# A change to a kernel

A Trainium2 kernel in raw Bass. Each change is traced through the code before it is run; then its result is given, and at the end why.

## The inputs

From the reference program:

~~~python
kernel_name = 'mk_seq_preln_d1_jaxref_r8_b6d8a0'
~~~

The reference program's inputs, by name, type and shape:

~~~text
L0_attn_x: float32 [16, 512, 128]
L0_attn_wq: float32 [128, 128]
L0_attn_wk: float32 [128, 128]
L0_attn_wv: float32 [128, 128]
L0_attn_wo: float32 [128, 128]
L0_ffn_wqkv: float32 [2, 128, 1536]
L0_ffn_q_scale: float32 [2, 64]
L0_ffn_k_scale: float32 [2, 64]
L0_ffn_wo: float32 [2, 512, 128]
L0_ffn_ln_g: float32 [2, 128]
L0_ffn_ln_b: float32 [2, 128]
L0_ffn_w1: float32 [2, 128, 682]
L0_ffn_b1: float32 [2, 682]
L0_ffn_w2: float32 [2, 341, 128]
L0_ffn_b2: float32 [2, 128]
~~~

## The kernel

This version passes the check below. Parts that the changes do not touch are left out, as marked.

~~~python
from contextlib import ExitStack
import numpy as np
import concourse.bass as bass
from concourse import mybir
ALU = mybir.AluOpType
ACT = mybir.ActivationFunctionType
AX = mybir.AxisListType
F32 = mybir.dt.float32
BF16 = mybir.dt.bfloat16
P = 128
B, S, D = 16, 512, 128
NT = S // P
LANES = 2
PAIRS = B // LANES
EPS = 1e-5
H1, E1 = 16, 8
VW = E1 + 1
SPLIT = 3
# ... lines 19 to 23 left out
L = 2
H2, E2, WIN = 8, 64, 64
INNER = H2 * E2
PAIR2 = H2 // 2
KEYS = WIN + P
UNITS = NT * PAIR2
HID = int(D * 4 * 2 / 3)
# ... lines 31 to 36 stand in the diff
        self.n, self.uses = n, uses
    def at(self, i, k=1, use=0):
        return i * (self.uses * self.n) + use * self.n + k
class Landed:
    def __init__(self, nc, ctx, name, n=1):
        self.sem = ctx.enter_context(nc.semaphore(name))
        self.n = n
    def before(self, i):
        return i * (16 * self.n)
    def now(self, i):
        return i * (16 * self.n) + 16 * self.n
class Chain:
    def __init__(self, nc, ctx, name, per_pair):
        self.sem = ctx.enter_context(nc.semaphore(name))
        self.per_pair, self.count = per_pair, 0
    def mark(self, ins):
        ins.then_inc(self.sem, 1)
        self.count += 1
        return self.count
    def wait(self, eng, i, mark):
        eng.wait_ge(self.sem, i * self.per_pair + mark)
    def link(self, eng, i, ins):
        self.wait(eng, i, self.mark(ins))
def build(nc, t, out):
    with ExitStack() as ctx:
        def sb(name, shape, dt=F32):
            return ctx.enter_context(nc.sbuf_tensor(name, shape, dt))
        def signal(name, n=1, uses=1):
            return Signal(nc, ctx, name, n, uses)
        def landed(name, n=1):
            return [Landed(nc, ctx, f"{name}{z}", n) for z in range(LANES)]
# ... lines 68 to 75 left out
        cos1 = sb("cos1", [P, S])
        sin1 = sb("sin1", [P, S])
        w1st = sb("w1st", [P, 6, P])
# ... lines 79 to 87 left out
        nhalf = sb("nhalf", [P, 2 * H2])
        X = [sb(f"X{z}", [P, NT, D]) for z in range(LANES)]
        Z = [sb(f"Z{z}", [P, NT, D]) for z in range(LANES)]
# ... lines 91 to 99 stand in the diff
        rec1 = [sb(f"rec1{z}", [P, NT, 4]) for z in range(LANES)]
# ... lines 101 to 106 stand in the diff
        QT = [sb(f"QT{z}", [P, 2, PAIR2, P]) for z in range(LANES)]
        VPB = [sb(f"VPB{z}", [P, 3, PAIR2, P]) for z in range(LANES)]
# ... lines 109 to 114 left out
        arr = [sb(f"arr{z}", [P, 8192]) for z in range(LANES)]
        QA = [a[:, 0:4096].bitcast(BF16).rearrange("p (h s) -> p h s", h=H1) for a in arr]
# ... lines 117 to 119 left out
        RS = [a[:, 2048:3072].rearrange("p (w c) -> p w c", w=2) for a in arr]
        QR = [a[:, 3072:4096].rearrange("p (w c) -> p w c", w=2) for a in arr]
        PR = [a[:, 4096:4864].rearrange("p (b h c) -> p b h c", b=2, h=2) for a in arr]
        PM = [a[:, 6144:6656].rearrange("p (b c) -> p b c", b=2) for a in arr]
# ... lines 124 to 137 stand in the diff
        parts_dram = [nc.dram_tensor(f"parts{z}", (2, SPLIT * E1, H1 * S), BF16, kind="Internal").ap()
                      for z in range(LANES)]
        consts = ctx.enter_context(nc.semaphore("consts"))
# ... lines 141 to 152 stand in the diff
        rope_sum = signal("rope_sum", n=2)
        part_hi = signal("part_hi", n=2)
        part_res = signal("part_res", n=2)
        part_mid = signal("part_mid", n=2)
        parts = signal("parts", n=2)
        stored = [landed("stored_q"), landed("stored_k")]
        laid = landed("laid", 2 * SPLIT + 1)
# ... lines 160 to 172 left out
        x1_ready = signal("x1_ready")
# ... lines 174 to 200 left out
        z_acc = signal("z_acc", n=NT, uses=L)
# ... lines 202 to 210 left out
        y_out = landed("y_out")
# ... lines 212 to 215 left out
        def _(sp):
# ... lines 217 to 227 left out
            ):
                sp.dma_start(dst, src).then_inc(consts, 16)
            for l in range(L):
                for c, (c0, w) in enumerate(CH):
                    sp.dma_start(w2[0:w, l, c, :], t["w2"][l, c0:c0 + w, :]).then_inc(consts, 16)
                sp.dma_start(rot[:, l, :, :, :], t["rot"]).then_inc(consts, 16)
# ... lines 234 to 253 stand in the diff
                                src = parts_dram[z][0, a * E1:(a + 1) * E1, :]
                                src = src.rearrange("(o p) c -> o p c", o=1).to_broadcast([SPLIT, E1, H1 * S])
                                dst = QA[z][r0:r0 + SPLIT * E1, :, :]
                            else:
                                src = parts_dram[z][1]
# ... lines 259 to 269 stand in the diff
                    sp.dma_start(out[batch].rearrange("(t p) d -> p t d", p=P),
# ... lines 271 to 276 stand in the diff
            pe.wait_ge(made, N_MADE)
            def turn(dst, src, n=NT):
# ... lines 279 to 304 stand in the diff
                        for r in range(NT):
                            qt = NT - 1 - r
# ... lines 307 to 309 left out
                            last = pe.matmul(region[z][:, c0 + w - P:c0 + w], identb[:, :], causal[:, :],
                                             start=False, stop=True)
                        last.then_inc(scored.sem[z], 1)
                for z in range(LANES):
# ... lines 314 to 318 left out
                    last.then_inc(nm_tr.sem[z], 1)
# ... lines 320 to 341 left out
                for h in range(H1):
                    for z in range(LANES):
                        if h == 0:
                            pe.wait_ge(maxed.sem[z], maxed.at(i, H1))
                            pe.wait_ge(nm_laid[z].sem, nm_laid[z].now(i))
                        else:
                            pe.wait_ge(exped.sem[z], exped.at(i, h))
                        for kt in range(NT):
# ... lines 350 to 352 left out
                            last = pe.matmul(region[z][:, c0:c0 + P], identb[:, :], causal_t[:, :],
                                             start=False, stop=True)
                        last.then_inc(scored_t.sem[z], 1)
# ... lines 356 to 361 left out
                for z in range(LANES):
                    pe.wait_ge(mg_ready.sem[z], mg_ready.at(i, 4))
# ... lines 364 to 370 stand in the diff
                    last.then_inc(wo_done.sem[z], 1)
                def project_qk(l, tt):
                    for z in range(LANES):
# ... lines 374 to 378 left out
                        for n in range(2):
                            mm = pe.matmul(bank[z][n], ZT[z][:, tt * P:(tt + 1) * P],
                                           wqkv[:, l, n * INNER:(n + 1) * INNER], start=True, stop=True)
                        mm.then_inc(qk_done.sem[z], 1)
# ... lines 383 to 430 left out
                def attend(l, u):
                    tt, j = u // PAIR2, u % PAIR2
                    for z in range(LANES):
# ... lines 434 to 441 left out
                        if tt:
                            mm = pe.matmul(dst, VPB[z][:, (tt - 1) % 3, j, :], PT[z][:, u % 2, 2 * P:3 * P],
                                           start=False, stop=True)
                        mm.then_inc(pv2.sem[z], 1)
                def merge(l, tt):
                    for z in range(LANES):
                        pe.wait_ge(ot_ready.sem[z], ot_ready.at(i, PAIR2 * (tt + 1), l))
                        if tt + 2 < NT:
                            pe.wait_ge(rot_done.sem[z], rot_done.at(i, tt + 3, l))
                        for j in range(PAIR2):
                            mm = pe.matmul(bank[z][1][:, 0:D], OT[z][:, j, :], wo2[:, l, j, :],
                                           start=(j == 0), stop=(j == PAIR2 - 1))
                        mm.then_inc(wo2_done.sem[z], 1)
# ... lines 455 to 461 stand in the diff
                    project_qk(l, 0)
                    project_v(l, 0)
                    turn_q(l, 0)
                    turn_k(l, 0)
                    for tt in range(NT):
                        for k in range(PAIR2):
# ... lines 468 to 475 left out
                            if k == 2 and tt < NT - 1:
                                project_v(l, tt + 1)
# ... lines 478 to 489 stand in the diff
                        pe.matmul(bank[z][2][:, 0:NT * 64], shift[:, :], Z[z][:, :, 64:128], start=True, stop=True)
# ... lines 491 to 500 stand in the diff
                    for z in range(LANES):
                        for c, (c0, w) in enumerate(CH):
# ... lines 503 to 506 left out
                    for z in range(LANES):
                        pe.wait_ge(hid.sem[z], hid.at(i, 3, l))
                        for tt in range(NT):
                            for c, (c0, w) in enumerate(CH):
                                mm = pe.matmul(bank[z][3][:, tt * P:(tt + 1) * P], G[z][0:w, c, tt * P:(tt + 1) * P],
                                               w2[0:w, l, c, :], start=(c == 0), stop=(c == 2))
                        mm.then_inc(down_mm.sem[z], 1)
        @block.vector
        def _(v):
            v.wait_ge(consts, 16 * (N_CONST + L * 8))
            for l in range(L):
                for n in range(4):
                    m = v.tensor_tensor(rot[:, l, n, :, :], rot[:, l, n, :, :],
                                        scl[:, l, n:n + 1, :].to_broadcast([P, NT, E2]), ALU.mult)
            m.then_inc(tables, 1)
# ... lines 522 to 582 stand in the diff
                        for r in range(NT):
                            c0, w = SEG[r]
                            ins = v.tensor_reduce(nmax[z][:, NT - 1 - r, h:h + 1], region[z][:, c0:c0 + w], AX.X,
                                                  ALU.max, negate=True)
                        ins.then_inc(maxed.sem[z], 1)
                for z in range(LANES):
# ... lines 589 to 593 left out
                    v.tensor_tensor(nparts[z][:, :, 2 * H1:3 * H1], nres[z][:, :, :], nparts[z][:, :, 1 * H1:2 * H1],
                                    ALU.subtract).then_inc(nm_parts.sem[z], 1)
                for g in range(4):
                    for z in range(LANES):
# ... lines 598 to 600 left out
                        for half in range(2):
                            c = (2 * half + 2 * z) % 4
                            dst = MG[z][:, :, (4 * g + 2 * half) * E1:(4 * g + 2 * half + 2) * E1]
                            ins = v.tensor_tensor(dst.rearrange("p t (c e) -> p t c e", c=2),
                                                  heads[:, :, c:c + 2, 0:E1],
                                                  rec1[z][:, :, c:c + 2].unsqueeze(3).to_broadcast([P, NT, 2, E1]),
# ... lines 607 to 620 stand in the diff
                            v.wait_ge(qk_done.sem[z], qk_done.at(i, tt + 1, l))
# ... lines 622 to 629 left out
                        for s in range(2):
                            o, n = 32 * s, 32 * (1 - s)
                            ins = v.tensor_tensor(
                                ds[:, :, o:o + 32], src[:, :, n:n + 32],
                                rot[:, l, 2 * w + 1, tt:tt + 1, o:o + 32].to_broadcast([P, H2, 32]), ALU.mult)
                        ins.then_inc((rot_done if w else q_rot).sem[z], 1)
# ... lines 636 to 678 left out
                def add_heads(l, tt):
                    for z in range(LANES):
                        v.wait_ge(wo2_done.sem[z], wo2_done.at(i, tt + 1, l))
                        v.tensor_tensor(Z[z][:, tt, :], bank[z][1][:, 0:D], Z[z][:, tt, :],
                                        ALU.add).then_inc(z_acc.sem[z], 1)
                for l in range(L):
# ... lines 685 to 690 left out
                    for tt in range(NT):
                        for k in range(PAIR2):
# ... lines 693 to 702 left out
                            if tt >= 1 and k == 2:
# ... lines 704 to 716 stand in the diff
                            v.wait_ge(gelu.sem[z], gelu.at(i, c + 1, l))
                            v.scalar_tensor_tensor(out=G[z][0:w, c, :], in0=bank[z][c][0:w, :],
                                                   scalar=b1[0:w, l, 0, c:c + 1], in1=G[z][0:w, c, :],
                                                   op0=ALU.add, op1=ALU.mult).then_inc(hid.sem[z], 1)
                    for z in range(LANES):
                        v.wait_ge(down_mm.sem[z], down_mm.at(i, 1, l))
                        v.wait_ge(z_b2.sem[z], z_b2.at(i, 1, l))
                        zf = Z[z][:, :, :].rearrange("p t d -> p (t d)")
                        v.tensor_tensor(zf, bank[z][3], zf, ALU.add).then_inc(z_out.sem[z], 1)
# ... lines 726 to 754 stand in the diff
                def evacuate(g):
                    for z in range(LANES):
                        a.wait_ge(pv_done.sem[z], pv_done.at(i, 2 * g + 2))
                        a.copy(U[z], bank[z][3]).then_inc(u_ready.sem[z], 1)
                for h in range(H1):
# ... lines 760 to 764 left out
                                     scale=SCALE1).then_inc(exped.sem[z], 1)
# ... lines 766 to 772 stand in the diff
                        if tt:
# ... lines 774 to 777 left out
                def v_over(l, tt):
                    for z in range(LANES):
                        a.wait_ge(v_done.sem[z], v_done.at(i, tt + 1, l))
                        if tt > 1:
                            a.wait_ge(pv2.sem[z], pv2.at(i, (tt - 1) * PAIR2, l))
# ... lines 783 to 785 left out
                        a.copy(VPB[z][0:64, tt % 3, :, 0:64], last64[:, :, 0, :]).then_inc(v2_ready.sem[z], 1)
                def k_over(l, tt):
                    for z in range(LANES):
                        a.wait_ge(k_tr.sem[z], k_tr.at(i, tt + 1, l))
                        a.copy(KT[z][:, :, WIN + tt * P:WIN + (tt + 1) * P],
                               bank[z][0].rearrange("p (j q) -> p j q", j=PAIR2)).then_inc(kt_ready.sem[z], 1)
# ... lines 792 to 816 left out
                for l in range(L):
                    for z in range(LANES):
                        a.wait_ge(zt_tr.sem[z], zt_tr.at(i, 1, l))
                        a.copy(ZT[z][0:64, :], bank[z][0][0:64, :])
                        a.copy(ZT[z][64:128, 1:S], bank[z][0][64:128, 0:S - 1]).then_inc(zt_ready.sem[z], 1)
# ... lines 822 to 824 left out
                    for tt in range(NT):
                        for k in range(PAIR2):
# ... lines 827 to 832 left out
                            if tt < NT - 1:
                                if k == 0:
                                    squares(l, tt + 1)
                                if k == 2:
# ... lines 837 to 847 stand in the diff
                        for c, (c0, w) in enumerate(CH):
                            a.wait_ge(gate_mm.sem[z], gate_mm.at(i, c + 1, l))
                            a.activation(G[z][0:w, c, :], bank[z][1 + c][0:w, :], ACT.Gelu,
                                         bias=b1[0:w, l, 1, c:c + 1]).then_inc(gelu.sem[z], 1)
        @block.gpsimd
        def _(g):
            for z in range(LANES):
                g.memset(XN[z][:, 0, 0:1], 0.0).then_inc(y_out[z].sem, 1)
# ... lines 856 to 858 left out
                g.memset(QT[z][:, :, :, :], 0.0).then_inc(made, 1)
# ... lines 860 to 873 stand in the diff
                            g.wait_ge(q_rot.sem[z], q_rot.at(i, tt + 1, l))
                            if tt:
                                g.wait_ge(q_tr.sem[z], q_tr.at(i, tt, l))
                            g.tensor_tensor(QR[z][:, 0, :], RC[z][:, 0, :], RS[z][:, 0, :], ALU.add).then_inc(q_ready.sem[z], 1)
# ... lines 878 to 880 left out
                        for z in range(LANES):
                            g.wait_ge(ss_ready.sem[z], ss_ready.at(i, tt + 1, l))
                            if tt > 1:
                                g.wait_ge(exp2.sem[z], exp2.at(i, (tt - 1) * PAIR2, l))
                            g.tensor_tensor(inv[z][:, tt % 2, :], ss[z][:, :], nhalf[:, :], ALU.pow).then_inc(inv_ready.sem[z], 1)
# ... lines 886 to 888 left out
                            g.tensor_tensor(QR[z][:, 1, :].rearrange("p (h e) -> p h e", h=H2),
# ... lines 890 to 899 stand in the diff
    f = np.float32
    bf = mybir.dt.np(BF16)
    q, k = np.arange(P)[:, None], np.arange(P)[None, :]
# ... lines 903 to 928 left out
def kernel(**inputs):
# ... lines 930 to 936 left out
    swapped = np.roll(np.arange(E2), E2 // 2)
    b1 = np.zeros((P, L, 2, 3), a["f_b1"].dtype)
    for c, (c0, w) in enumerate(CH):
# ... lines 940 to 946 stand in the diff
        "lgb": np.stack([a["f_ln_g"].T, a["f_ln_b"].T], axis=2),
        "scl": np.stack([a["f_q_scale"], a["f_q_scale"][:, swapped], a["f_k_scale"], a["f_k_scale"][:, swapped]], axis=1),
# ... lines 949 to 957 left out
~~~

## The check

Each version is built for the chip and then run in the instruction-level simulator with its race detector on. The run must end, and the outputs must be finite and agree with the reference within bounds. A version can fail by a data race, a semaphore race, a deadlock, NaN or inf, wrong values, a read of memory that it has not written, or a refusal by the build. The simulator fills memory that was never written with NaN and refuses most reads of bytes that still belong to an earlier tile.

## Change 1, to the kernel above

~~~diff
--- before.py
+++ after.py
@@ -31,6 +31,11 @@
 CH = [(0, 128), (128, 128), (256, HID - 256)]
 NEG = -3.0e38
 DVE_ORDER = 174
+class Next:
+    def __init__(self, i):
+        self.i = i
+    def __mul__(self, n):
+        return self.i * n + n
 class Signal:
     def __init__(self, nc, ctx, name, n=1, uses=1):
         self.sem = [ctx.enter_context(nc.semaphore(f"{name}_{z}")) for z in range(LANES)]
@@ -91,9 +96,13 @@
         XN = [sb(f"XN{z}", [P, NT, D]) for z in range(LANES)]
         ZT = [sb(f"ZT{z}", [P, S]) for z in range(LANES)]
         stats = [sb(f"stats{z}", [P, NT, 12]) for z in range(LANES)]
+        stats_next = [sb(f"stats_next{z}", [P, NT, 12]) for z in range(LANES)]
         mv = [sb(f"mv{z}", [P, NT, 2]) for z in range(LANES)]
+        mv_next = [sb(f"mv_next{z}", [P, NT, 2]) for z in range(LANES)]
         veps = [sb(f"veps{z}", [P, NT]) for z in range(LANES)]
+        veps_next = [sb(f"veps_next{z}", [P, NT]) for z in range(LANES)]
         rstd = [sb(f"rstd{z}", [P, NT]) for z in range(LANES)]
+        rstd_next = [sb(f"rstd_next{z}", [P, NT]) for z in range(LANES)]
         nmax = [sb(f"nmax{z}", [P, NT, H1]) for z in range(LANES)]
         nres = [sb(f"nres{z}", [P, NT, H1]) for z in range(LANES)]
         nparts = [sb(f"nparts{z}", [P, NT, P], BF16) for z in range(LANES)]
@@ -101,6 +110,7 @@
         V1 = [sb(f"V1{z}", [P, NT, H1 * VW + 32 - VW]) for z in range(LANES)]
         mix = [sb(f"mix{z}", [P, 1536]) for z in range(LANES)]
         qkp = [m[:, :].bitcast(BF16).rearrange("p (w a s) -> p w a s", w=2, a=SPLIT) for m in mix]
+        X_next = [m[:, 0:512].rearrange("p (t d) -> p t d", t=NT) for m in mix]
         U = [m[:, 0:512] for m in mix]
         MG = [m[:, 512:1024].rearrange("p (t c) -> p t c", t=NT) for m in mix]
         NMT = [m[:, 1024:1280].bitcast(BF16) for m in mix]
@@ -124,14 +134,16 @@
         PP = [a[:, 6656:6912].rearrange("p (b c) -> p b c", b=2) for a in arr]
         PT = [a[:, 4864:5632].rearrange("p (b c) -> p b c", b=2) for a in arr]
         OT = [a[:, 5632:6144].rearrange("p (j q) -> p j q", j=PAIR2) for a in arr]
-        G = [a[:, 0:3 * S].rearrange("p (c s) -> p c s", c=3) for a in arr]
+        rope_t = [a[:, 0:1024].rearrange("p (w c) -> p w c", w=2) for a in arr]
+        rope_s = [a[:, 1024:2048].rearrange("p (w c) -> p w c", w=2) for a in arr]
         prob = [sb(f"prob{z}", [P, 4 * SCORES]) for z in range(LANES)]
         PT1 = [p[:, :].rearrange("p (b c) -> p b c", b=4) for p in prob]
         KT = [p[:, 0:PAIR2 * (WIN + S)].rearrange("p (j s) -> p j s", j=PAIR2) for p in prob]
         V2 = [p[:, 2304:3328].rearrange("p (b c) -> p b c", b=2) for p in prob]
         XT = [p[:, 4608:5120] for p in prob]
-        rope_s = [p[:, 0:1024].rearrange("p (w c) -> p w c", w=2) for p in prob]
-        rope_t = [p[:, 1024:2048].rearrange("p (w c) -> p w c", w=2) for p in prob]
+        G = [p[:, 2048:2048 + 3 * S].rearrange("p (c s) -> p c s", c=3) for p in prob]
+        XN_next = [p[:, 3584:4096].rearrange("p (t d) -> p t d", t=NT) for p in prob]
+        XT_next = [p[:, 4096:4608] for p in prob]
         ps = ctx.enter_context(nc.psum_tensor("ps", [P, 8, 512], F32))
         bank = [[ps[:, 4 * z + n, :] for n in range(4)] for z in range(LANES)]
         region = [ps[:, 4 * z:4 * z + 3, :].rearrange("p b c -> p (b c)") for z in range(LANES)]
@@ -141,12 +153,18 @@
         made = ctx.enter_context(nc.semaphore("made"))
         tables = ctx.enter_context(nc.semaphore("tables"))
         x_in = landed("x_in")
-        ln_var = signal("ln_var", uses=2 + L)
-        ln_rstd = signal("ln_rstd", uses=2 + L)
-        ln_out = signal("ln_out", uses=2 + L)
-        tr_done = signal("tr_done", uses=2 + L)
-        xt_ready = signal("xt_ready", uses=2 + L)
-        proj = signal("proj", n=4)
+        x_next_in = landed("x_next_in")
+        next_var = signal("next_var")
+        next_rstd = signal("next_rstd")
+        next_ln = signal("next_ln")
+        next_tr = signal("next_tr")
+        next_xt = signal("next_xt")
+        ln_var = signal("ln_var", uses=1 + L)
+        ln_rstd = signal("ln_rstd", uses=1 + L)
+        ln_out = signal("ln_out", uses=1 + L)
+        tr_done = signal("tr_done", uses=1 + L)
+        xt_ready = signal("xt_ready", uses=1 + L)
+        proj = signal("proj", n=2)
         v1_done = signal("v1_done")
         v1_ready = signal("v1_ready")
         roped = signal("roped", n=2)
@@ -234,20 +252,19 @@
                 for n in range(4):
                     sp.dma_start(scl[:, l, n, :],
                                  t["scl"][l:l + 1, n, :].to_broadcast([P, E2])).then_inc(consts, 16)
-            with sp.Fori(0, PAIRS) as i:
-                row = [sp.snap(i * LANES + z) for z in range(LANES)]
-                for z in range(LANES):
-                    batch = row[z]
-                    sp.dma_start(X[z][:, :, :],
-                                 t["x"][batch].rearrange("(t p) d -> p t d", p=P)).then_inc(x_in[z].sem, 16)
+            def load_next(batches):
+                for z in range(LANES):
+                    sp.dma_start(X_next[z], t["x"][batches[z]].rearrange("(t p) d -> p t d", p=P)).then_inc(
+                        x_next_in[z].sem, 16)
+            def lay_out(n):
                 for z in range(LANES):
                     for w in range(2):
-                        sp.wait_ge(parts.sem[z], parts.at(i, w + 1))
+                        sp.wait_ge(parts.sem[z], parts.at(n, w + 1))
                         sp.dma_start(parts_dram[z][w].rearrange("(a p) (h s) -> (p h) a s", a=SPLIT, h=H1),
                                      qkp[z][:, w, :, :]).then_inc(stored[w][z].sem, 16)
                 for z in range(LANES):
                     for w in range(2):
-                        sp.wait_ge(stored[w][z].sem, stored[w][z].now(i))
+                        sp.wait_ge(stored[w][z].sem, stored[w][z].now(n))
                         for a in range(SPLIT):
                             r0 = a * SPLIT * E1
                             if w == 0:
@@ -259,11 +276,22 @@
                                 dst = KA[z][r0:r0 + SPLIT * E1, :, :]
                             sp.dma_start(dst, src).then_inc(laid[z].sem, 16)
                     sp.dma_start(KA[z][QK_ROWS:ROWS, :, :], t["ones"]).then_inc(laid[z].sem, 16)
+            load_next(list(range(LANES)))
+            lay_out(0)
+            with sp.Fori(0, PAIRS) as i:
+                row = [sp.snap(i * LANES + z) for z in range(2 * LANES)]
+                for z in range(LANES):
+                    sp.dma_start(X[z][:, :, :],
+                                 t["x"][row[z]].rearrange("(t p) d -> p t d", p=P)).then_inc(x_in[z].sem, 16)
                 for z in range(LANES):
                     sp.wait_ge(nmt_ready.sem[z], nmt_ready.at(i, 1))
                     for a in range(SPLIT):
                         sp.dma_start(QA[z][QK_ROWS + a:QK_ROWS + a + 1, :, :],
                                      NMT[z][a * H1:(a + 1) * H1, :]).then_inc(nm_laid[z].sem, 16)
+                for z in range(LANES):
+                    sp.wait_ge(x1_ready.sem[z], x1_ready.at(i, 1))
+                load_next(row[LANES:])
+                lay_out(Next(i))
                 for z in range(LANES):
                     batch = row[z]
                     sp.wait_ge(fin.sem[z], fin.at(i, 1))
@@ -271,6 +299,7 @@
                                  XN[z][:, :, :]).then_inc(y_out[z].sem, 16)
             for z in range(LANES):
                 sp.wait_ge(y_out[z].sem, 1 + 16 * PAIRS)
+                sp.wait_ge(laid[z].sem, laid[z].now(PAIRS))
         @block.tensor
         def _(pe):
             pe.wait_ge(consts, 16 * (N_CONST + L * 8))
@@ -279,26 +308,35 @@
                 for tt in range(n):
                     last = pe.transpose(dst[:, tt * P:(tt + 1) * P], src(tt), ident[:, :])
                 return last
+            def next_turn(n):
+                for z in range(LANES):
+                    pe.wait_ge(next_ln.sem[z], next_ln.at(n, 1))
+                    turn(bank[z][0], lambda tt: XN_next[z][:, tt, :]).then_inc(next_tr.sem[z], 1)
+            def next_project(n, w):
+                for z in range(LANES):
+                    if w:
+                        pe.wait_ge(roped.sem[z], roped.at(n, 1))
+                    else:
+                        pe.wait_ge(next_xt.sem[z], next_xt.at(n, 1))
+                    for m in range(2):
+                        mm = pe.matmul(bank[z][m], w1st[:, 2 * w + m, :], XT_next[z], start=True, stop=True)
+                    mm.then_inc(proj.sem[z], 1)
+            def next_values(n):
+                for z in range(LANES):
+                    pe.wait_ge(roped.sem[z], roped.at(n, 2))
+                    for tt in range(NT):
+                        mm = pe.matmul(bank[z][0][:, tt * P:(tt + 1) * P], XT_next[z][:, tt * P:(tt + 1) * P],
+                                       w1st[:, 4, :], start=True, stop=True)
+                    mm.then_inc(v1_done.sem[z], 1)
+            next_turn(0)
+            next_project(0, 0)
+            next_project(0, 1)
+            next_values(0)
             with pe.Fori(0, PAIRS) as i:
-                for z in range(LANES):
-                    pe.wait_ge(ln_out.sem[z], ln_out.at(i, 1, 0))
-                    turn(bank[z][3], lambda tt: XN[z][:, tt, :]).then_inc(tr_done.sem[z], 1)
-                for z in range(LANES):
-                    pe.wait_ge(xt_ready.sem[z], xt_ready.at(i, 1, 0))
-                    for n in range(4):
-                        pe.matmul(bank[z][n], w1st[:, n, :], XT[z], start=True,
-                                  stop=True).then_inc(proj.sem[z], 1)
-                for z in range(LANES):
-                    pe.wait_ge(roped.sem[z], roped.at(i, 1))
-                    for tt in range(NT):
-                        last = pe.matmul(bank[z][0][:, tt * P:(tt + 1) * P], XT[z][:, tt * P:(tt + 1) * P],
-                                         w1st[:, 4, :], start=True, stop=True)
-                    last.then_inc(v1_done.sem[z], 1)
                 for h in range(H1):
                     for z in range(LANES):
                         if h == 0:
                             pe.wait_ge(v1_ready.sem[z], v1_ready.at(i, 1))
-                            pe.wait_ge(roped.sem[z], roped.at(i, 2))
                             pe.wait_ge(laid[z].sem, laid[z].now(i))
                         else:
                             pe.wait_ge(maxed.sem[z], maxed.at(i, h))
@@ -364,7 +402,7 @@
                     pe.wait_ge(exped.sem[z], exped.at(i, H1))
                     turn(bank[z][0], lambda tt: MG[z][:, tt, :]).then_inc(tr_done.sem[z], 1)
                 for z in range(LANES):
-                    pe.wait_ge(xt_ready.sem[z], xt_ready.at(i, 1, 1))
+                    pe.wait_ge(xt_ready.sem[z], xt_ready.at(i, 1, 0))
                     for tt in range(NT):
                         last = pe.matmul(bank[z][1][:, tt * P:(tt + 1) * P], XT[z][:, tt * P:(tt + 1) * P],
                                          w1st[:, 5, :], start=True, stop=True)
@@ -455,7 +493,7 @@
                 for l in range(L):
                     for z in range(LANES):
                         if l == 0:
-                            pe.wait_ge(ln_out.sem[z], ln_out.at(i, 1, 1))
+                            pe.wait_ge(ln_out.sem[z], ln_out.at(i, 1, 0))
                         else:
                             pe.wait_ge(z_out.sem[z], z_out.at(i, 1, l - 1))
                         turn(bank[z][0], lambda tt: Z[z][:, tt, :]).then_inc(zt_tr.sem[z], 1)
@@ -478,12 +516,26 @@
                             if u >= 2:
                                 attend(l, u - 2)
                             if k == 2 and tt >= 1:
+                                if l == L - 1 and tt == NT - 1:
+                                    for z in range(LANES):
+                                        pe.wait_ge(roped.sem[z], roped.at(Next(i), 1))
                                 merge(l, tt - 1)
                             if k == 3 and tt < NT - 1:
                                 turn_k(l, tt + 1)
+                            if l == L - 1 and tt == NT - 1:
+                                if k == 0:
+                                    next_turn(Next(i))
+                                if k == 1:
+                                    next_project(Next(i), 0)
+                                if k == 3:
+                                    for z in range(LANES):
+                                        pe.wait_ge(z_acc.sem[z], z_acc.at(i, NT - 1, l))
+                                    next_project(Next(i), 1)
                     turn_p(l, UNITS - 1)
                     attend(l, UNITS - 2)
                     attend(l, UNITS - 1)
+                    if l == L - 1:
+                        next_values(Next(i))
                     merge(l, NT - 1)
                     for z in range(LANES):
                         pe.wait_ge(z_acc.sem[z], z_acc.at(i, NT, l))
@@ -491,10 +543,12 @@
                         pe.matmul(bank[z][2][:, 64:NT * 64], corner[:, :], Z[z][:, 0:NT - 1, 64:128], start=False,
                                   stop=True, skip_group_check=True).then_inc(shifted.sem[z], 1)
                     for z in range(LANES):
-                        pe.wait_ge(ln_out.sem[z], ln_out.at(i, 1, 2 + l))
+                        pe.wait_ge(ln_out.sem[z], ln_out.at(i, 1, 1 + l))
+                        if l == L - 1:
+                            pe.wait_ge(v1_ready.sem[z], v1_ready.at(Next(i), 1))
                         turn(bank[z][0], lambda tt: XN[z][:, tt, :]).then_inc(tr_done.sem[z], 1)
                     for z in range(LANES):
-                        pe.wait_ge(xt_ready.sem[z], xt_ready.at(i, 1, 2 + l))
+                        pe.wait_ge(xt_ready.sem[z], xt_ready.at(i, 1, 1 + l))
                         for c, (c0, w) in enumerate(CH):
                             pe.matmul(bank[z][1 + c][0:w, :], w1[:, l, HID + c0:HID + c0 + w], XT[z],
                                       start=True, stop=True).then_inc(gate_mm.sem[z], 1)
@@ -522,61 +576,73 @@
             v.wait_ge(tables, 1)
             v.wait_ge(made, N_MADE)
             chain = Chain(nc, ctx, "dve_order", DVE_ORDER)
+            this = (stats, mv, veps, rstd), ln_var, ln_rstd, ln_out
+            following = (stats_next, mv_next, veps_next, rstd_next), next_var, next_rstd, next_ln
+            def moments(i, pieces, which):
+                (stats, mv, veps, _), var, _, _ = which
+                counted = []
+                for z in range(LANES):
+                    for tt in range(NT):
+                        n = len(pieces(z, tt))
+                        for m, piece in enumerate(pieces(z, tt)):
+                            if z == 1 and tt == NT - 1 and m == n - 1:
+                                chain.wait(v, i, counted[0])
+                            ins = v.bn_stats(stats[z][:, tt, 6 * m:6 * m + 6], piece)
+                    counted.append(chain.mark(ins))
+                for z in range(LANES):
+                    for tt in range(NT):
+                        ins = v.bn_aggr(mv[z][:, tt, :], stats[z][:, tt, 0:6 * n])
+                    chain.link(v, i, ins)
+                    if z == 0:
+                        chain.wait(v, i, counted[1])
+                    v.tensor_scalar(veps[z][:, :], mv[z][:, :, 1], EPS, None, ALU.add).then_inc(var.sem[z], 1)
+            def normalise(n, z, dst, pieces, which, use=0):
+                (_, mv, _, rstd), _, root, done = which
+                v.wait_ge(root.sem[z], root.at(n, 1, use))
+                for tt in range(NT):
+                    c = 0
+                    for piece in pieces(z, tt):
+                        w = piece.shape[-1]
+                        ins = v.tensor_scalar(dst[z][:, tt, c:c + w], piece, mv[z][:, tt, 0:1],
+                                              rstd[z][:, tt:tt + 1], ALU.subtract, ALU.mult)
+                        c += w
+                ins.then_inc(done.sem[z], 1)
+            next_x = lambda z, tt: [X_next[z][:, tt, :]]
+            def next_moments(n, i):
+                for z in range(LANES):
+                    v.wait_ge(x_next_in[z].sem, x_next_in[z].now(n))
+                moments(i, next_x, following)
+            def next_normalise(n):
+                for z in range(LANES):
+                    normalise(n, z, XN_next, next_x, following)
+            def next_rope(n, w):
+                for z in range(LANES):
+                    v.wait_ge(proj.sem[z], proj.at(n, w + 1))
+                    v.tensor_tensor(rope_t[z][:, w, :], bank[z][0], cos1[:, :], ALU.mult)
+                    v.tensor_tensor(rope_s[z][:, w, :], bank[z][1], sin1[:, :],
+                                    ALU.mult).then_inc(roped.sem[z], 1)
+            def next_sum(n, w):
+                for z in range(LANES):
+                    v.wait_ge(roped.sem[z], roped.at(n, w + 1))
+                    v.tensor_tensor(rope_t[z][:, w, :], rope_t[z][:, w, :], rope_s[z][:, w, :],
+                                    ALU.add).then_inc(rope_sum.sem[z], 1)
+            def next_rest(n, w):
+                for z in range(LANES):
+                    v.wait_ge(part_hi.sem[z], part_hi.at(n, w + 1))
+                    v.tensor_tensor(rope_s[z][:, w, :], rope_t[z][:, w, :], qkp[z][:, w, 0, :],
+                                    ALU.subtract).then_inc(part_res.sem[z], 1)
+            def next_low(n, w):
+                for z in range(LANES):
+                    v.wait_ge(part_mid.sem[z], part_mid.at(n, w + 1))
+                    v.tensor_tensor(qkp[z][:, w, 2, :], rope_s[z][:, w, :], qkp[z][:, w, 1, :],
+                                    ALU.subtract).then_inc(parts.sem[z], 1)
+            next_moments(0, 0)
+            next_normalise(0)
+            for step in (next_rope, next_sum, next_rest, next_low):
+                for w in range(2):
+                    step(0, w)
+            before_loop = chain.count
             with v.Fori(0, PAIRS) as i:
-                def moments(pieces):
-                    counted = []
-                    for z in range(LANES):
-                        for tt in range(NT):
-                            n = len(pieces(z, tt))
-                            for m, piece in enumerate(pieces(z, tt)):
-                                if z == 1 and tt == NT - 1 and m == n - 1:
-                                    chain.wait(v, i, counted[0])
-                                ins = v.bn_stats(stats[z][:, tt, 6 * m:6 * m + 6], piece)
-                        counted.append(chain.mark(ins))
-                    for z in range(LANES):
-                        for tt in range(NT):
-                            ins = v.bn_aggr(mv[z][:, tt, :], stats[z][:, tt, 0:6 * n])
-                        chain.link(v, i, ins)
-                        if z == 0:
-                            chain.wait(v, i, counted[1])
-                        v.tensor_scalar(veps[z][:, :], mv[z][:, :, 1], EPS, None, ALU.add).then_inc(ln_var.sem[z], 1)
-                def normalise(z, dst, pieces, use):
-                    v.wait_ge(ln_rstd.sem[z], ln_rstd.at(i, 1, use))
-                    for tt in range(NT):
-                        c = 0
-                        for piece in pieces(z, tt):
-                            w = piece.shape[-1]
-                            ins = v.tensor_scalar(dst[z][:, tt, c:c + w], piece, mv[z][:, tt, 0:1],
-                                                  rstd[z][:, tt:tt + 1], ALU.subtract, ALU.mult)
-                            c += w
-                    ins.then_inc(ln_out.sem[z], 1)
-                for z in range(LANES):
-                    v.wait_ge(x_in[z].sem, x_in[z].now(i))
-                moments(lambda z, tt: [X[z][:, tt, :]])
-                for z in range(LANES):
-                    v.wait_ge(y_out[z].sem, 1 + y_out[z].before(i))
-                    normalise(z, XN, lambda z, tt: [X[z][:, tt, :]], 0)
-                for z in range(LANES):
-                    for w in range(2):
-                        v.wait_ge(proj.sem[z], proj.at(i, 2 * w + 2))
-                        v.tensor_tensor(rope_t[z][:, w, :], bank[z][2 * w], cos1[:, :], ALU.mult)
-                        v.tensor_tensor(rope_s[z][:, w, :], bank[z][2 * w + 1], sin1[:, :],
-                                        ALU.mult).then_inc(roped.sem[z], 1)
-                for z in range(LANES):
-                    for w in range(2):
-                        v.wait_ge(roped.sem[z], roped.at(i, w + 1))
-                        v.tensor_tensor(rope_t[z][:, w, :], rope_t[z][:, w, :], rope_s[z][:, w, :],
-                                        ALU.add).then_inc(rope_sum.sem[z], 1)
-                for z in range(LANES):
-                    for w in range(2):
-                        v.wait_ge(part_hi.sem[z], part_hi.at(i, w + 1))
-                        v.tensor_tensor(rope_s[z][:, w, :], rope_t[z][:, w, :], qkp[z][:, w, 0, :],
-                                        ALU.subtract).then_inc(part_res.sem[z], 1)
-                for z in range(LANES):
-                    for w in range(2):
-                        v.wait_ge(part_mid.sem[z], part_mid.at(i, w + 1))
-                        v.tensor_tensor(qkp[z][:, w, 2, :], rope_s[z][:, w, :], qkp[z][:, w, 1, :],
-                                        ALU.subtract).then_inc(parts.sem[z], 1)
                 for h in range(H1):
                     for z in range(LANES):
                         v.wait_ge(scored.sem[z], scored.at(i, h + 1))
@@ -607,14 +673,15 @@
                                                   ALU.mult)
                         ins.then_inc(mg_ready.sem[z], 1)
                 for z in range(LANES):
+                    v.wait_ge(x_in[z].sem, x_in[z].now(i))
                     v.wait_ge(wo_done.sem[z], wo_done.at(i, 1))
                     v.tensor_tensor(X[z][:, :, :].rearrange("p t d -> p (t d)"), bank[z][1],
                                     X[z][:, :, :].rearrange("p t d -> p (t d)"), ALU.add).then_inc(x1_ready.sem[z], 1)
                 for z in range(LANES):
                     v.wait_ge(x1_ready.sem[z], x1_ready.at(i, 1))
-                moments(lambda z, tt: [X[z][:, tt, :]])
-                for z in range(LANES):
-                    normalise(z, Z, lambda z, tt: [X[z][:, tt, :]], 1)
+                moments(i, lambda z, tt: [X[z][:, tt, :]], this)
+                for z in range(LANES):
+                    normalise(i, z, Z, lambda z, tt: [X[z][:, tt, :]], this, 0)
                 def rotate(l, tt, w):
                     for z in range(LANES):
                         if w == 0:
@@ -704,13 +771,35 @@
                                 add_heads(l, tt - 1)
                             if tt < NT - 1 and k == 3:
                                 q_over(l, tt + 1)
+                            if l == L - 1:
+                                if u == UNITS - PAIR2 - 1:
+                                    next_moments(Next(i), i)
+                                if u == UNITS - PAIR2:
+                                    next_normalise(Next(i))
+                                if u == UNITS - 3:
+                                    next_rope(Next(i), 0)
+                                if u == UNITS - 2:
+                                    next_sum(Next(i), 0)
+                                if u == UNITS - 1:
+                                    next_rope(Next(i), 1)
+                                    next_rest(Next(i), 0)
+                    if l == L - 1:
+                        next_low(Next(i), 0)
                     add_heads(l, NT - 1)
+                    halves = lambda z, tt: [Z[z][:, tt, 0:64], bank[z][2][:, tt * 64:(tt + 1) * 64]]
+                    if l == L - 1:
+                        next_sum(Next(i), 1)
                     for z in range(LANES):
                         v.wait_ge(shifted.sem[z], shifted.at(i, 1, l))
-                    halves = lambda z, tt: [Z[z][:, tt, 0:64], bank[z][2][:, tt * 64:(tt + 1) * 64]]
-                    moments(halves)
-                    for z in range(LANES):
-                        normalise(z, XN, halves, 2 + l)
+                    moments(i, halves, this)
+                    if l == L - 1:
+                        next_rest(Next(i), 1)
+                    for z in range(LANES):
+                        if l == 0:
+                            v.wait_ge(y_out[z].sem, 1 + y_out[z].before(i))
+                        normalise(i, z, XN, halves, this, 1 + l)
+                    if l == L - 1:
+                        next_low(Next(i), 1)
                     for z in range(LANES):
                         for c, (c0, w) in enumerate(CH):
                             v.wait_ge(up_mm.sem[z], up_mm.at(i, c + 1, l))
@@ -726,29 +815,35 @@
                 for z in range(LANES):
                     v.wait_ge(z_out.sem[z], z_out.at(i, 1, L - 1))
                     v.tensor_tensor(XN[z][:, :, :], X[z][:, :, :], Z[z][:, :, :], ALU.add).then_inc(fin.sem[z], 1)
-            assert chain.count == DVE_ORDER, chain.count
+            assert chain.count - before_loop == DVE_ORDER, chain.count - before_loop
         @block.scalar
         def _(a):
             a.wait_ge(consts, 16 * (N_CONST + L * 8))
             a.wait_ge(made, N_MADE)
-            with a.Fori(0, PAIRS) as i:
-                def to_xt(use, src_bank):
-                    for z in range(LANES):
-                        a.wait_ge(tr_done.sem[z], tr_done.at(i, 1, use))
-                        a.copy(XT[z], bank[z][src_bank]).then_inc(xt_ready.sem[z], 1)
-                to_xt(0, 3)
-                for z in range(LANES):
-                    a.wait_ge(v1_done.sem[z], v1_done.at(i, 1))
+            def next_x_over(n):
+                for z in range(LANES):
+                    a.wait_ge(next_tr.sem[z], next_tr.at(n, 1))
+                    a.copy(XT_next[z], bank[z][0]).then_inc(next_xt.sem[z], 1)
+            def next_high(n, w):
+                for z in range(LANES):
+                    a.wait_ge(rope_sum.sem[z], rope_sum.at(n, w + 1))
+                    a.copy(qkp[z][:, w, 0, :], rope_t[z][:, w, :]).then_inc(part_hi.sem[z], 1)
+            def next_middle(n, w):
+                for z in range(LANES):
+                    a.wait_ge(part_res.sem[z], part_res.at(n, w + 1))
+                    a.copy(qkp[z][:, w, 1, :], rope_s[z][:, w, :]).then_inc(part_mid.sem[z], 1)
+            def next_v_over(n):
+                for z in range(LANES):
+                    a.wait_ge(v1_done.sem[z], v1_done.at(n, 1))
                     a.copy(V1[z][:, :, 0:H1 * VW].rearrange("p t (h e) -> p t h e", h=H1)[:, :, :, 0:E1],
                            bank[z][0].rearrange("p (t h e) -> p t h e", t=NT, h=H1)).then_inc(v1_ready.sem[z], 1)
-                for z in range(LANES):
-                    for w in range(2):
-                        a.wait_ge(rope_sum.sem[z], rope_sum.at(i, w + 1))
-                        a.copy(qkp[z][:, w, 0, :], rope_t[z][:, w, :]).then_inc(part_hi.sem[z], 1)
-                for z in range(LANES):
-                    for w in range(2):
-                        a.wait_ge(part_res.sem[z], part_res.at(i, w + 1))
-                        a.copy(qkp[z][:, w, 1, :], rope_s[z][:, w, :]).then_inc(part_mid.sem[z], 1)
+            next_x_over(0)
+            next_high(0, 0)
+            next_high(0, 1)
+            next_middle(0, 0)
+            next_middle(0, 1)
+            next_v_over(0)
+            with a.Fori(0, PAIRS) as i:
                 for z in range(LANES):
                     a.wait_ge(nm_tr.sem[z], nm_tr.at(i, 1))
                     a.copy(NMT[z], bank[z][3][:, 0:256].bitcast(BF16)).then_inc(nmt_ready.sem[z], 1)
@@ -766,7 +861,9 @@
                     if h % 4 == 0 and h >= 4:
                         evacuate(h // 4 - 1)
                 evacuate(3)
-                to_xt(1, 0)
+                for z in range(LANES):
+                    a.wait_ge(tr_done.sem[z], tr_done.at(i, 1, 0))
+                    a.copy(XT[z], bank[z][0]).then_inc(xt_ready.sem[z], 1)
                 def squares(l, tt):
                     for z in range(LANES):
                         a.wait_ge(qk_done.sem[z], qk_done.at(i, tt + 1, l))
@@ -837,11 +934,22 @@
                                     v_over(l, tt + 1)
                                 if k == 3:
                                     k_over(l, tt + 1)
+                            elif l == L - 1:
+                                if k == 0:
+                                    next_x_over(Next(i))
+                                if k == 2:
+                                    next_high(Next(i), 0)
+                                if k == 3:
+                                    next_middle(Next(i), 0)
                     p_over(l, UNITS - 1)
                     o_over(l, UNITS - 2)
                     o_over(l, UNITS - 1)
-                    for z in range(LANES):
-                        a.wait_ge(tr_done.sem[z], tr_done.at(i, 1, 2 + l))
+                    if l == L - 1:
+                        next_v_over(Next(i))
+                        next_high(Next(i), 1)
+                        next_middle(Next(i), 1)
+                    for z in range(LANES):
+                        a.wait_ge(tr_done.sem[z], tr_done.at(i, 1, 1 + l))
                         a.activation(XT[z], bank[z][0], ACT.Identity, scale=lgb[:, l, 0:1],
                                      bias=lgb[:, l, 1:2]).then_inc(xt_ready.sem[z], 1)
                     for z in range(LANES):
@@ -860,14 +968,18 @@
                 g.memset(VPB[z][:, :, :, :], 0.0).then_inc(made, 1)
             g.memset(nhalf[:, :], -0.5).then_inc(made, 1)
             g.wait_ge(made, N_MADE)
+            def next_root(n):
+                for z in range(LANES):
+                    g.wait_ge(next_var.sem[z], next_var.at(n, 1))
+                    g.tensor_tensor(rstd_next[z][:, :], veps_next[z][:, :], nhalf[:, 0:NT],
+                                    ALU.pow).then_inc(next_rstd.sem[z], 1)
+            next_root(0)
             with g.Fori(0, PAIRS) as i:
                 def root(z, use):
                     g.wait_ge(ln_var.sem[z], ln_var.at(i, 1, use))
                     g.tensor_tensor(rstd[z][:, :], veps[z][:, :], nhalf[:, 0:NT], ALU.pow).then_inc(ln_rstd.sem[z], 1)
                 for z in range(LANES):
                     root(z, 0)
-                for z in range(LANES):
-                    root(z, 1)
                 for l in range(L):
                     for tt in range(NT):
                         for z in range(LANES):
@@ -890,10 +1002,12 @@
                                             RC[z][:, 1, :].rearrange("p (h e) -> p h e", h=H2),
                                             inv[z][:, tt % 2, H2:2 * H2].unsqueeze(2).to_broadcast([P, H2, E2]),
                                             ALU.mult).then_inc(k_ready.sem[z], 1)
-                    for z in range(LANES):
-                        root(z, 2 + l)
-                    for z in range(LANES):
-                        g.wait_ge(ln_out.sem[z], ln_out.at(i, 1, 2 + l))
+                    if l == L - 1:
+                        next_root(Next(i))
+                    for z in range(LANES):
+                        root(z, 1 + l)
+                    for z in range(LANES):
+                        g.wait_ge(ln_out.sem[z], ln_out.at(i, 1, 1 + l))
                         g.tensor_tensor(Z[z][:, :, :], Z[z][:, :, :], b2[:, l:l + 1, :].to_broadcast([P, NT, D]),
                                         ALU.add).then_inc(z_b2.sem[z], 1)
 def constants():
@@ -940,7 +1054,7 @@
         for s in range(2):
             b1[0:w, :, s, c] = a["f_b1"][:, s * HID + c0:s * HID + c0 + w].T
     arrays = {
-        "x": a["a_x"],
+        "x": np.concatenate([a["a_x"], a["a_x"][:LANES]]),
         "w1st": np.stack([by_width(a["a_wq"], same), by_width(a["a_wq"], turned), by_width(a["a_wk"], same),
                           by_width(a["a_wk"], turned), a["a_wv"].T, a["a_wo"].T], axis=1),
         "wqkv": a["f_wqkv"], "wo2": a["f_wo"], "w1": a["f_w1"], "w2": a["f_w2"], "b1": b1, "b2": a["f_b2"],
~~~

### Trace

1. Hunks in order.
- `Next` gives `i*n + n`.
- New SBUF: `stats_next`, `mv_next`, `veps_next`, `rstd_next`.
- `X_next` is mix 0:512. `rope_t`/`rope_s` move to arr 0:1024 and 1024:2048. `G` moves to prob 2048:3584, `XN_next` is prob 3584:4096, `XT_next` is prob 4096:4608.
- Semaphores: `x_next_in` and the `next_*` set are new; `ln_*`, `tr_done`, `xt_ready` lose one use; `proj` has n=2.
- SP: prologue load and layout; in the loop `load_next`, then `lay_out(Next(i))`; a final `laid` wait.
- PE: prologue; next-pair matmuls in units 12 to 15 of the last layer and after it, in banks 0 and 1.
- DVE, ACT, Pool: matching prologues and inserts; the `y_out` and `x_in` waits move; the chain assert subtracts the prologue.
- Host: `x` gains LANES rows.

2. Semaphore arithmetic. `at(Next(i), k)` gives `(i+1)*uses*n + use*n + k`, the value `at(i+1, k)` would have. With `proj` n=2, the prologue posts 1 and 2, and trip 0 posts 3 and 4 (`proj.at(Next(0),1)` = 3). Trip 7 posts 17 and 18. `laid` has n=7: three Q, three K and one ones DMA, so `now(PAIRS)` = 112*9 = 1008 after nine layouts. Counts agree.

3. Chain count. One `moments` call makes 2 marks and 2 links, so 4. Before, the loop held four calls (x, x1, halves twice); now it holds x1, halves twice and next. The loop total stays 174, with 4 before it. A loop wait is `i*174 + mark`, with marks starting at 5, and the semaphore enters trip i at `4 + 174*i`. `next_moments(Next(i), i)` passes plain `i` to the chain. No mismatch.

4. Row bound. `row` reaches 7*2+3 = 17, and the host array has 16+2 = 18 rows. The declaration of the DRAM tensor is left out; the host-side shape fits.

5. mix. Does the X_next load hit live data? It follows `x1_ready.at(i,1)`; U was read by PE before that, and SP itself waited `stored` for the old qkp. MG was read by PE before `wo_done`. `NMT` at 1024:1280 is not touched by the load. Later `next_high(0)` writes f32 columns 0:256, over X_next. It waits for `rope_sum`, which follows `next_normalise` on DVE through next_ln, next_tr, next_xt, proj and roped. The overlap is ordered. Writes to columns 1024:1280 come after PE has waited for `nm_laid`.

6. arr 0:2048. The attention buffers RC and one other may lie here; their lines are left out. Can Pool still read RC for tile 3 when DVE writes `rope_t` at unit 13? Pool's `next_root(Next(i))` comes after its whole tile loop, and `next_normalise` at unit 12 waits for `next_rstd`, so the tile 3 reads that gate it are finished; Pool's tensor_tensor split by core is covered because `next_ln` is reached only after DVE waited, and PE's `score` of tile 3 needs the turned keys, which need `k_ready`. That orders the Pool outputs themselves before unit 13.

7. Layout into QA/KA, the whole of arr. SP waits `parts` for both w and both lanes before any QA or KA DMA. The second `parts` is the last reader of `rope_s`, after the halves normalise. By then PE has run all attends and `merge(l,3)`, since `z_acc` and `shifted` precede it. G no longer lies in arr, so FFN does not collide. parts_dram is rewritten only after PE waited `laid` for the older layout.

8. prob. PT1 is past when layer 0 starts. G at 2048:3584 overlaps KT (0:2304) and V2 (2304:3328). Gelu waits `gate_mm`, issued after every attend; the Trainium skill's TensorE page says matmuls start and complete in program order, so KT and V2 reads are over. Layer 1 rewrites KT after `k_tr`, behind layer 0's down matmuls. XN_next and XT_next lie beyond G and end at 4608, where XT starts. Next trip's PT1 writes wait for `scored_t`, behind all these PE reads. Disjoint or ordered.

9. Banks. Unit 12: `next_turn` writes bank 0. Its earlier content, turned K of tile 3, was copied by `k_over`, and `next_ln` follows DVE's unit 12. Unit 13: `next_project(…,0)` waits `next_xt`, so bank 0 is read; bank 1's earlier content, turned Q of tile 3, was copied by `q_over` at unit 11. Unit 14: PE waits `roped` 1 before merge 2 writes bank 1. Unit 15: `z_acc` at NT-1 = 3 covers the third `add_heads`, and then w=1 writes. `next_values` waits `roped` 2, so merge 3 also finds bank 1 free. The turn of XN into bank 0 waits for `v1_ready`. No open bank conflict.

10. Next trip's scores write banks 0 to 2 without the removed `roped` wait. Bank 0's V copy is covered by `v1_ready`; FFN's reads by `hid` 3, which PE waited for before the down matmuls. Bank 3 is first reused after `nm_parts`, behind DVE's `z_out`.

11. Could the waits form a ring? DVE 12 waits on Pool, which waits at most for `next_var`, posted by DVE after unit 11. PE 12 waits DVE 12; ACT 12 waits PE 12; PE 13 waits ACT 12; DVE 13 waits PE 13; PE 14 waits DVE 13; DVE 14 waits merge 2; ACT 14 waits DVE 14; PE 15 waits `z_acc` 3; DVE 15 waits PE 15; ACT 15 waits `part_res` 1. After the loop: merge 3, `add_heads` 3, `next_sum` 1, ACT high 1, moments, `next_rest` 1, ACT middle 1, next_low 1. PE's shift needs only `z_acc` 4, and Pool's `next_root` precedes `root(z, 2)`. Each edge points back. The prologue runs likewise: both highs, both rests, both middles, both lows.

12. Moved waits. The first XN write is now the layer 0 normalise, with `1 + y_out.before(i)` ahead of it. X is first read at the x1 sum, with `x_in.now(i)` ahead; its reload follows SP's `fin` wait. V1 is rewritten after all PV matmuls.

13. Space and legality. The new tensors add about 512 bytes per partition and 12 semaphores; Pool's new pow reads SBUF only, and PSUM sources go to DVE and ACT.

14. The riskiest access is the QA/KA refill of arr during FFN, closed by `sp.wait_ge(parts.sem[z], parts.at(n, w + 1))` for both w. The unseen attention lines leave some doubt. The forecast is that this version passes.

Verdict before the run: it passes the check (chance of passing: 83 in 100).

### Result

The version passed the check.

## Why change 1 passed

A near version failed with a semaphore race:

~~~text
SemaphoreRace: The program ends on core 0 but no engine of the core is ordered after these semaphore increments. Wait for each on core 0 before the program ends (a plain Pool drain also waits for Pool's own DMAs):
  semaphore $149 laid0: SP (I-173) (incremented it to 912), SP (I-174) (incremented it to 928), SP (I-175) (incremented it to 944), 3 more, and last SP (I-180) (incremented it to 1008)
  semaphore $150 laid1: SP (I-182) (incremented it to 912), SP (I-183) (incremented it to 928), SP (I-184) (incremented it to 944), 3 more, and last SP (I-189) (incremented it to 1008)
~~~

From that version to this one:

~~~diff
--- before.py
+++ after.py
@@ -300,4 +300,5 @@
             for z in range(LANES):
                 sp.wait_ge(y_out[z].sem, 1 + 16 * PAIRS)
+                sp.wait_ge(laid[z].sem, laid[z].now(PAIRS))
         @block.tensor
         def _(pe):
~~~

The change shifts the layout one pair ahead: `lay_out(0)` before the loop, then `lay_out(Next(i))` in each of eight trips, so nine layouts run. Each posts 7 DMAs of 16 on `laid`, 112 per layout and 1008 in all. PE waits `laid[z].now(i)`, which reaches only 896 at i = 7. The ninth layout feeds no pair, so no PE wait covers it.

Without the added line nothing does. The near version's message lists exactly these increments: 912, 928, 944, 3 more, and 1008, on `laid0` and `laid1`, seven each. 912 is 896 + 16. The rule is the message's: some engine of the core must be ordered after each of these DMA increments before the program ends. The only differing line, `sp.wait_ge(laid[z].sem, laid[z].now(PAIRS))`, waits for 8*112 + 112 = 1008.

In the kernel before the change there were eight layouts, and PE's wait on `now(7)` was 896, the last value, so it needed no such line. The other products of the extra pass have waiters: SP waits `parts` and `stored`, DVE waits `x_next_in`, and PE waits `v1_ready` at `Next(i)`.

The trace in hindsight. Step 2 came closest: it counted nine layouts and 1008 for `now(PAIRS)`, and that count fits the message. It used it only as a check of arithmetic, and did not ask which wait covers the ninth layout. Step 14 named the QA/KA refill as riskiest, whereas the near run broke at the program's end.

Steps 6, 9 and 10 rest partly on left-out lines: where RC lies, the `kt_ready` wait behind "copied by `k_over`", and the `nm_parts` wait before bank 3. Step 7 takes KA's columns unseen. The pass settles these doubts, the ring of step 11 and the space of step 13 for the simulator; a chip run is not run.

To carry over. When work is moved one trip ahead with a prologue, count the passes that no later trip consumes, and check that each semaphore their DMAs raise is waited for up to its final value before the program ends.
